# A change to a kernel

A Trainium2 kernel in Tile for eight cores. Each change is traced through the code before it is run; then its result is given, and at the end why.

## The kernel

This version passes the check below.

~~~python
import numpy as np
import concourse.bass as bass
import concourse.tile as tile
from concourse import mybir
AF = mybir.ActivationFunctionType
ALU = mybir.AluOpType
AX = mybir.AxisListType
F32 = mybir.dt.float32
F16 = mybir.dt.float16
BF16 = mybir.dt.bfloat16
I32 = mybir.dt.int32
U32 = mybir.dt.uint32
U16 = mybir.dt.uint16
def input_shard_spec():
    return {"x": (("core_a", "core_b", "hbm"), None, None, None)}
LAYOUT16 = {}
LAYOUT32 = {}
def _consts():
    p = np.arange(128)
    c = p % 32
    b = p // 32
    eye32 = (c[:, None] == c[None, :]).astype(np.float32)
    parts16 = []
    def add16(name, a):
        a = np.asarray(a, np.float32).reshape(128, -1)
        off = sum(q.shape[1] for q in parts16)
        LAYOUT16[name] = (off, a.shape[1])
        parts16.append(a)
    vl = np.zeros((128, 64))
    vh = np.zeros((128, 64))
    for h2 in range(64):
        vl[2 * h2, h2] = vl[2 * h2 + 1, h2] = 0.5
        vh[2 * h2, h2], vh[2 * h2 + 1, h2] = -0.5, 0.5
    add16("VL", vl)
    add16("VH", vh)
    add16("ID", np.eye(128))
    sgn = np.array([[1, -1, -1, 1], [1, -1, 1, -1], [1, 1, -1, -1], [1, 1, 1, 1]], np.float32)
    m1 = np.zeros((128, 128))
    for pb in range(4):
        for pos in range(4):
            for ch in range(32):
                m1[32 * pb + ch, 32 * pos + ch] = 0.5 * sgn[pos, pb]
    add16("M1", m1)
    m3 = np.zeros((128, 4, 128))
    for g in range(4):
        for pos in range(4):
            for ch in range(32):
                m3[32 * g + ch, g, 32 * pos + ch] = 0.5
    add16("M3", m3)
    sel = np.zeros((128, 2, 64))
    for pos in range(4):
        i, j = pos // 2, pos % 2
        for ch in range(32):
            sel[32 * pos + ch, i, 32 * j + ch] = 1
    add16("SEL", sel)
    ca = np.zeros((128, 128))
    ca[p % 32 == 0] = 1
    ca[p % 32 == 1] = 4096
    add16("CA", ca)
    add16("CB", np.full((128, 128), 4096.0))
    add16("CC", np.ones((128, 128)))
    add16("RB", np.full((128, 512), -3072.0))
    add16("RC", np.tile(np.arange(512) / 512.0, (128, 1)))
    k16 = np.concatenate(parts16, 1).astype(np.float16)
    parts32 = []
    def add32(name, a):
        a = np.asarray(a, np.float32).reshape(128, -1)
        off = sum(q.shape[1] for q in parts32)
        LAYOUT32[name] = (off, a.shape[1])
        parts32.append(a)
    add32("A", 0.25 * eye32)
    add32("B", 0.5 * eye32 * (b[:, None] == 0))
    add32("ONES", np.ones((128, 128)))
    add32("NHALF", np.full((128, 128), -0.5))
    add32("eps3", np.full((128, 1), 1e-3))
    add32("pm5", np.full((128, 1), -0.5))
    add32("pp5", np.full((128, 1), 0.5))
    add32("nm2", np.where(b == 0, -2.0, 0.0))
    add32("mhl", np.where(b >= 2, 1.0, 0.0))
    add32("slh", np.where(b < 2, -0.5, 0.5))
    add32("mh", np.where(c == 0, 1.0, 0.0))
    add32("mB", np.where(c == 1, 3072.0, 0.0))
    k32 = np.concatenate(parts32, 1).astype(np.float32)
    return k16, k32
def kernel(tc, ins, outs):
    nc = tc.nc
    PSUM = bass.MemoryType.PSUM
    k16, k32 = _consts()
    d16 = nc.inline_tensor(k16)
    d32 = nc.inline_tensor(k32)
    V, S, G, T = nc.vector, nc.scalar, nc.gpsimd, nc.tensor
    I = {k.replace("L0_conv_", "").replace("L1_conv_", ""): v for k, v in ins.items()}
    mm = T.matmul
    pools = []
    def pool(name, **kw):
        cm = tc.tile_pool(name=name, **kw)
        p = cm.__enter__()
        pools.append(cm)
        return p
    sp = pool("sb", bufs=1)
    dp = pool("db", bufs=2)
    def sb(name, shape, dt):
        return sp.tile(shape, dt, name=name)
    xs = sp.tile([128, 4096], BF16, tag="big0", name="xs")
    xv = I["x"][0].rearrange("h w c -> h (w c)")
    for q in range(4):
        nc.sync.dma_start(xs[:, q * 1024:(q + 1) * 1024], xv[:, q * 1024:(q + 1) * 1024])
    c16 = sb("c16", list(k16.shape), F16)
    nc.scalar.dma_start(c16[:, :384], d16[:, :384])
    c32 = sb("c32", list(k32.shape), F32)
    nc.scalar.dma_start(c32[:], d32[:])
    def K16(n):
        o, l = LAYOUT16[n]
        return c16[:, o:o + l]
    def K32(n):
        o, l = LAYOUT32[n]
        return c32[:, o:o + l]
    w1r = sb("w1r", [128, 38, 32], BF16)
    V.memset(w1r[0:32], 0.0)
    TB = {5: 0, 3: 25, 2: 34}
    for k in (5, 3, 2):
        G.dma_start(w1r[32:128, TB[k]:TB[k] + k * k, :], I["w1%d" % k].rearrange("a b i o -> i (a b) o"))
    vec = sb("vec", [16, 128], BF16)
    names = ["b15", "b13", "b12", "b25", "b23", "b22", "bd1", "bd2", "bd3", "bcb", "bn_gamma", "bn_beta", "bn_mean", "bn_var", "bhf"]
    V.memset(vec[:], 40.0)
    for r, n in enumerate(names):
        eng = (nc.sync, nc.scalar)[r % 2]
        eng.dma_start(vec[r:r + 1, :].rearrange("p (q c) -> p q c", q=4), I[n][:].unsqueeze(0).broadcast_to([4, 32]).unsqueeze(0))
    nc.sync.dma_start(vec[15:16, 32:128], I["bca"][:].unsqueeze(0))
    w2 = sb("w2", [128, 38, 32], BF16)
    wd = sb("wd", [128, 27, 32], BF16)
    wca = sb("wca", [128, 128], BF16)
    V.memset(wca[:, 0:32], 0.0)
    for k in (5, 3, 2):
        for q in range(4):
            (nc.sync, G)[q % 2].dma_start(w2[32 * q:32 * q + 32, TB[k]:TB[k] + k * k, :], I["w2%d" % k].rearrange("a b i o -> i (a b) o"))
    for l in range(3):
        for q in range(4):
            (nc.sync, G)[q % 2].dma_start(wd[32 * q:32 * q + 32, 9 * l:9 * l + 9, :], I["wd%d" % (l + 1)].rearrange("a b i o -> i (a b) o"))
    for q in range(4):
        nc.sync.dma_start(wca[32 * q:32 * q + 32, 32:128], I["wca"][0, 0])
    nc.sync.dma_start(c16[:, 384:], d16[:, 384:])
    wcb = sb("wcb", [128, 9, 32], BF16)
    G.dma_start(wcb[:], I["wcb"].rearrange("a b i o -> i (a b) o"))
    whf = sb("whf", [128, 32], BF16)
    V.memset(whf[0:32], 0.0)
    G.dma_start(whf[32:128], I["whf"][0, 0])
    cbn = sb("cbn", [128, 4, 32], BF16)
    G.dma_start(cbn[:], I["codebook"].rearrange("(k p) c -> p k c", p=128))
    H = sb("H", [128, 68, 68], F16)
    G.memset(H[:], 0.0)
    Y = {k: sb("Y%d" % k, [128, 20, 68], F16) for k in (5, 3, 2)}
    for k in (5, 3, 2):
        G.memset(Y[k][:], 0.0)
    D1 = sb("D1", [128, 8, 4, 68], F16)
    D2 = sb("D2", [128, 20, 68], F16)
    D3 = sb("D3", [128, 8, 4, 68], F16)
    for t in (D1, D2, D3):
        G.memset(t[:], 0.0)
    P = sb("P", [128, 66, 66], F16)
    G.memset(P[:], 0.0)
    lh = sp.tile([128, 64, 2, 32], F16, tag="big1", name="lh")
    xp = xs[:].rearrange("h (w j c) -> h w j c", j=2, c=32)
    for q in range(4):
        sl = slice(16 * q, 16 * q + 16)
        V.tensor_tensor(lh[:, sl, 0, :], xp[:, sl, 0, :], xp[:, sl, 1, :], op=ALU.add)
        V.tensor_tensor(lh[:, sl, 1, :], xp[:, sl, 1, :], xp[:, sl, 0, :], op=ALU.subtract)
    st = sb("st", [128, 8, 6], F32)
    vt = sb("vt", [128, 16], F32)
    with tc.tile_pool(name="ps1", bufs=1, space=PSUM) as pp:
        for q in range(8):
            ps = pp.tile([128, 512], F32, tag="dw", bufs=5, name="dw")
            for w in range(8):
                w2i = 8 * q + w
                for bd in range(4):
                    mm(ps[32 * bd:32 * bd + 32, 64 * w:64 * w + 64], lh[:, w2i, bd // 2, :], K16("VH" if bd % 2 else "VL"),
                       start=(w == 0), stop=(w == 7), skip_group_check=True)
            S.activation(H[:, 2:66, 2 + 8 * q:10 + 8 * q].rearrange("p h w -> p w h"), ps[:].rearrange("p (w h) -> p w h", w=8), AF.Identity)
            V.bn_stats(st[:, q, :], ps[:])
        pv = pp.tile([128, 16], F32, tag="sm", bufs=2, name="pv")
        mm(pv[:], vec[:], K16("ID")[0:16, 0:16], start=True, stop=True)
        V.tensor_copy(vt[:], pv[:])
        mv = sb("mv", [128, 2], F32)
        V.bn_aggr(mv[:], st[:])
        ex = sb("ex", [128, 1], F32)
        V.scalar_tensor_tensor(ex[:], mv[:, 0:1], mv[:, 0:1], mv[:, 1:2], op0=ALU.mult, op1=ALU.add)
        pst = pp.tile([128, 2], F32, tag="sm", bufs=2, name="pst")
        mm(pst[:, 0:1], K32("A"), ex[:], start=True, stop=True, skip_group_check=True)
        mm(pst[:, 1:2], K32("B"), mv[:, 0:1], start=True, stop=True, skip_group_check=True)
        sm = sb("sm", [128, 2], F32)
        V.tensor_copy(sm[:], pst[:])
        vv = sb("vv", [128, 1], F32)
        V.scalar_tensor_tensor(vv[:], sm[:, 1:2], sm[:, 1:2], sm[:, 0:1], op0=ALU.mult, op1=ALU.subtract)
        V.tensor_scalar(vv[:], vv[:], -1.0, 1e-5, op0=ALU.mult, op1=ALU.add)
        rs = sb("rs", [128, 1], F32)
        G.tensor_tensor(rs[:], vv[:], K32("pm5"), op=ALU.pow)
        w1 = sb("w1", [128, 38, 32], F16)
        V.tensor_scalar(w1[:, 0:25], w1r[:, 0:25], rs[:], None, op0=ALU.mult)
        V.tensor_scalar(w1[:, 25:38], w1r[:, 25:38], rs[:], None, op0=ALU.mult)
        cbr = sb("cbr", [128, 4, 4, 32], BF16)
        for q in range(4):
            V.tensor_copy(cbr[:, :, q, :], cbn[:])
        cbe = sb("cbe", [128, 4, 2, 8, 16], BF16)
        for q in range(8):
            G.tensor_copy(cbe[:, :, :, q, :], cbn[:].rearrange("p k (q e) -> p k e q", e=2))
        cbT = sb("cbT", [128, 512], F32)
        cbq = sb("cbq", [128, 512], F32)
        pc = pp.tile([128, 512], F32, tag="sm", bufs=2, name="pc")
        for k in range(4):
            mm(pc[:, 128 * k:128 * k + 128], cbr[:, k].rearrange("p q c -> p (q c)"), K16("ID"), start=(k == 0), stop=(k == 3), skip_group_check=True)
        V.tensor_copy(cbT[:], pc[:])
        V.tensor_tensor(cbq[:], cbT[:], cbT[:], op=ALU.mult)
        tab = sb("tab", [128, 1536, 2], BF16)
        G.memset(tab[:], 0.0)
        for e in range(2):
            pt = pp.tile([128, 512], F32, tag="sm", bufs=2, name="pt")
            for k in range(4):
                mm(pt[:, 128 * k:128 * k + 128], cbe[:, k, e].rearrange("p q c -> p (q c)"), K16("ID"), start=(k == 0), stop=(k == 3), skip_group_check=True)
            V.tensor_copy(tab[:, 512:1024, e], pt[:])
        cmx = sb("cmx", [128, 2], F32)
        pn = pp.tile([128, 512], F32, tag="sm", bufs=2, name="pn")
        mm(pn[:], K32("NHALF")[0:32, :], cbq[0:32, :], start=True, stop=True)
        V.tensor_reduce(cmx[:, 0:1], pn[:], axis=AX.X, op=ALU.min)
        V.tensor_scalar(cmx[:, 0:1], cmx[:, 0:1], -1.0, 1e-30, op0=ALU.mult, op1=ALU.add)
        V.tensor_scalar(cmx[:, 1:2], cmx[:, 0:1], 2.0, None, op0=ALU.mult)
        cm = sb("cm", [128, 1], F32)
        G.tensor_tensor(cm[:], cmx[:, 1:2], K32("pp5"), op=ALU.pow)
    hs = sb("hs", [128, 1], F32)
    V.tensor_scalar(hs[:], sm[:, 1:2], K32("nm2"), rs[:], op0=ALU.mult, op1=ALU.mult)
    hfn = sb("hfn", [128, 64, 64], F16)
    G.tensor_scalar(hfn[:], H[:, 2:66, 2:66], rs[:], hs[:], op0=ALU.mult, op1=ALU.add)
    dg = sb("dg", [128, 1], F32)
    V.tensor_scalar(dg[:], K32("mhl"), rs[:], 1.0, op0=ALU.mult, op1=ALU.add)
    M1s = sb("M1s", [128, 128], F16)
    V.tensor_scalar(M1s[:], K16("M1"), dg[:], None, op0=ALU.mult)
    M2 = sb("M2", [128, 4, 32], F16)
    for q in range(4):
        V.tensor_scalar(M2[:, q, :], whf[:], -0.5 if q < 2 else 0.5, None, op0=ALU.mult)
    bhp = sb("bhp", [128, 1], F32)
    V.tensor_scalar(bhp[:], vt[:, 14:15], K32("slh"), None, op0=ALU.mult)
    bds = sb("bds", [128, 3], F32)
    for l, e in enumerate((3, 5, 7)):
        V.tensor_scalar(bds[:, l:l + 1], vt[:, 6 + l:7 + l], 2.0 ** -e, None, op0=ALU.mult)
    sg = sb("sg", [128, 2], F32)
    vb = sb("vb", [128, 1], F32)
    V.tensor_tensor(vb[:], vt[:, 13:14], K32("eps3"), op=ALU.add)
    G.tensor_tensor(vb[:], vb[:], K32("pm5"), op=ALU.pow)
    V.tensor_tensor(sg[:, 0:1], vb[:], vt[:, 10:11], op=ALU.mult)
    V.tensor_tensor(sg[:, 1:2], vt[:, 9:10], vt[:, 12:13], op=ALU.subtract)
    V.tensor_scalar(sg[:, 1:2], sg[:, 1:2], sg[:, 0:1], vt[:, 11:12], op0=ALU.mult, op1=ALU.add)
    def lrelu(dst, u):
        V.scalar_tensor_tensor(dst, u, 0.3, u, op0=ALU.mult, op1=ALU.max)
    xf = sp.tile([128, 4, 64, 16], F16, tag="big0", name="xf")
    xg = sp.tile([128, 64, 64], F16, tag="big1", name="xg")
    st2 = sb("st2", [128, 8, 6], F32)
    am = sb("am", [128, 8], F32)
    with tc.tile_pool(name="ps2", bufs=1, space=PSUM, reuse_waits="tile") as pp:
        for bi, k in enumerate((5, 3, 2)):
            ps = pp.tile([128, 2, 512], F32, tag="c1", bufs=2, name="c1")
            o = {5: 2, 3: 1, 2: 0}[k]
            for h in range(2):
                for t in range(k * k):
                    dy, dx = t // k - o, t % k - o
                    for g in range(4):
                        r0 = 2 + 16 * g + 8 * h + dy
                        mm(ps[32 * g:32 * g + 32, h, :], w1[:, TB[k] + t, :], H[:, r0:r0 + 8, 2 + dx:66 + dx],
                           start=(t == 0), stop=(t == k * k - 1), skip_group_check=True)
                u = dp.tile([128, 512], F16, tag="u1", name="u1")
                S.activation(u[:], ps[:, h, :], AF.Identity, bias=vt[:, bi:bi + 1])
                lrelu(Y[k][:, 2 + 8 * h:10 + 8 * h, 2:66], u[:].rearrange("p (a b) -> p a b", a=8))
            yk = Y[k]
            for g in range(4):
                if g > 0 and k != 2:
                    G.tensor_copy(yk[32 * g:32 * g + 32, 0:2, 2:66], yk[32 * g - 32:32 * g, 16:18, 2:66])
                if g < 3:
                    G.tensor_copy(yk[32 * g:32 * g + 32, 18:20, 2:66], yk[32 * g + 32:32 * g + 64, 2:4, 2:66])
        acc = sb("acc", [128, 4, 4, 64], F16)
        for bi, k in enumerate((5, 3, 2)):
            pz = pp.tile([128, 4, 512], F32, tag="z", bufs=1, name="z")
            o = {5: 2, 3: 1, 2: 0}[k]
            for t in range(k * k):
                dy, dx = t // k - o, t % k - o
                for c in range(4):
                    for g in range(4):
                        r0 = 2 + 4 * c + dy
                        mm(pz[32 * c:32 * c + 32, g, 0:256], w2[32 * g:32 * g + 32, TB[k] + t, :],
                           Y[k][32 * g:32 * g + 32, r0:r0 + 4, 2 + dx:66 + dx],
                           start=(t == 0), stop=(t == k * k - 1), skip_group_check=True)
            u = dp.tile([128, 4, 4, 64], F16, tag="u2", name="u2")
            S.activation(u[:].rearrange("p a g b -> p g a b"), pz[:, :, 0:256].rearrange("p g (a b) -> p g a b", a=4), AF.Identity, bias=vt[:, 3 + bi:4 + bi])
            if bi == 0:
                lrelu(acc[:], u[:])
            else:
                v = dp.tile([128, 4, 4, 64], F16, tag="v2", name="v2")
                lrelu(v[:], u[:])
                if bi == 1:
                    V.tensor_tensor(acc[:], acc[:], v[:], op=ALU.add)
                else:
                    V.tensor_tensor(D1[:, 2:6, :, 2:66].rearrange("p a g b -> p (a g) b"), acc[:].rearrange("p a g b -> p (a g) b"), v[:].rearrange("p a g b -> p (a g) b"), op=ALU.add)
        def halo_q(D):
            for c in range(4):
                e0, e1 = (V, G)[c % 2], (G, V)[c % 2]
                if c > 0:
                    e0.tensor_copy(D[32 * c:32 * c + 32, 0:2, :, 2:66].rearrange("p a g b -> p (a g) b"), D[32 * c - 32:32 * c, 4:6, :, 2:66].rearrange("p a g b -> p (a g) b"))
                else:
                    e0.tensor_copy(D[0:32, 0:2, 1:4, 2:66], D[96:128, 4:6, 0:3, 2:66])
                if c < 3:
                    e1.tensor_copy(D[32 * c:32 * c + 32, 6:8, :, 2:66].rearrange("p a g b -> p (a g) b"), D[32 * c + 32:32 * c + 64, 2:4, :, 2:66].rearrange("p a g b -> p (a g) b"))
                else:
                    e1.tensor_copy(D[96:128, 6:8, 0:3, 2:66], D[0:32, 2:4, 1:4, 2:66])
        def halo_g(D):
            for g in range(4):
                if g > 0:
                    V.tensor_copy(D[32 * g:32 * g + 32, 0:2, 2:66], D[32 * g - 32:32 * g, 16:18, 2:66])
                if g < 3:
                    G.tensor_copy(D[32 * g:32 * g + 32, 18:20, 2:66], D[32 * g + 32:32 * g + 64, 2:4, 2:66])
        def dil(l, src, quarter):
            pz = pp.tile([128, 4, 512], F32, tag="z", bufs=1, name="z")
            for t in range(9):
                dy, dx = 2 * (t // 3 - 1), 2 * (t % 3 - 1)
                for a in range(4):
                    for b in range(4):
                        if quarter:
                            rhs = src[32 * b:32 * b + 32, 2 + dy:6 + dy, a, 2 + dx:66 + dx]
                        else:
                            rhs = src[32 * b:32 * b + 32, 2 + 4 * a + dy:6 + 4 * a + dy, 2 + dx:66 + dx]
                        mm(pz[32 * a:32 * a + 32, b, 0:256], wd[32 * b:32 * b + 32, 9 * l + t, :], rhs,
                           start=(t == 0), stop=(t == 8), skip_group_check=True)
            sc = (2.0 ** -3, 2.0 ** -2, 2.0 ** -2)[l]
            if quarter:
                u = dp.tile([128, 4, 256], F16, tag="u3", name="u3")
                S.activation(u[:], pz[:, :, 0:256], AF.Identity, bias=bds[:, l:l + 1], scale=sc)
            else:
                u = dp.tile([128, 4, 4, 64], F16, tag="u2", name="u2")
                S.activation(u[:].rearrange("p a g b -> p g a b"), pz[:, :, 0:256].rearrange("p g (a b) -> p g a b", a=4), AF.Identity, bias=bds[:, l:l + 1], scale=sc)
            return u
        halo_q(D1)
        u = dil(0, D1, True)
        lrelu(D2[:, 2:18, 2:66], u[:].rearrange("p g (a b) -> p (g a) b", a=4))
        halo_g(D2)
        u = dil(1, D2, False)
        lrelu(D3[:, 2:6, :, 2:66].rearrange("p a g b -> p (a g) b"), u[:].rearrange("p a g b -> p (a g) b"))
        halo_q(D3)
        u = dil(2, D3, True)
        d3 = sb("d3", [128, 1024], F16)
        lrelu(d3[:], u[:].rearrange("p g n -> p (g n)"))
        S.preload_act_table(AF.Sigmoid)
        for h in range(2):
            pz = pp.tile([128, 4, 512], F32, tag="z", bufs=1, name="z")
            for g in range(4):
                mm(pz[:, g, :], wca[32 * g:32 * g + 32, :], d3[32 * g:32 * g + 32, 512 * h:512 * h + 512], start=True, stop=True)
            al = dp.tile([128, 4, 512], F16, tag="al", name="al")
            for g2 in range(2):
                S.activation(al[:, 2 * g2:2 * g2 + 2], pz[:, 2 * g2:2 * g2 + 2, :], AF.Sigmoid, bias=vt[:, 15:16], scale=2.0 ** 7)
            for g in range(4):
                r0 = 16 * g + 8 * h
                V.tensor_tensor(P[:, 1 + r0:9 + r0, 1:65], al[:, g].rearrange("p (a b) -> p a b", a=8), hfn[:, r0:r0 + 8, :], op=ALU.mult)
        pc = pp.tile([128, 2, 512], F32, tag="c1", bufs=2, name="c1")
        pL = sb("pL", [128, 1024], F16)
        for h in range(2):
            for t in range(9):
                dy, dx = t // 3 - 1, t % 3 - 1
                for g in range(4):
                    r0 = 1 + 16 * g + 8 * h + dy
                    mm(pc[32 * g:32 * g + 32, h, :], wcb[:, t, :], P[:, r0:r0 + 8, 1 + dx:65 + dx],
                       start=(t == 0), stop=(t == 8), skip_group_check=True)
            S.activation(pL[:, 512 * h:512 * h + 512], pc[:, h, :], AF.Silu, bias=sg[:, 1:2], scale=sg[:, 0:1])
        m3 = K16("M3").rearrange("p (g n) -> p g n", g=4)
        for h in range(2):
            for g in range(4):
                r0 = 16 * g + 8 * h
                ps = pp.tile([128, 512], F32, tag="c1", bufs=2, name="x1")
                mm(ps[:], M1s[:], H[:, 2 + r0:10 + r0, 2:66], start=True, stop=False)
                mm(ps[:], M2[:].rearrange("p q c -> p (q c)"), P[:, 1 + r0:9 + r0, 1:65], start=False, stop=False)
                mm(ps[:], m3[:, g, :], pL[:, 512 * h:512 * h + 512], start=False, stop=True)
                S.activation(xf[:, g, :, 8 * h:8 * h + 8].rearrange("p w h -> p h w"), ps[:].rearrange("p (h w) -> p h w", h=8), AF.Identity, bias=bhp[:])
                S.activation(xg[:, :, r0:r0 + 8].rearrange("p w h -> p h w"), ps[:].rearrange("p (h w) -> p h w", h=8), AF.Identity, bias=bhp[:])
                q = 4 * h + g
                V.bn_stats(st2[:, q, :], xf[:, g, :, 8 * h:8 * h + 8])
                V.tensor_reduce(am[:, q:q + 1], xf[:, g, :, 8 * h:8 * h + 8], axis=AX.XY, op=ALU.max, apply_absolute_value=True)
    with tc.tile_pool(name="ps3", bufs=1, space=PSUM, reuse_waits="tile") as pp:
        mv2 = sb("mv2", [128, 3], F32)
        V.bn_aggr(mv2[:, 0:2], st2[:])
        V.scalar_tensor_tensor(mv2[:, 1:2], mv2[:, 0:1], mv2[:, 0:1], mv2[:, 1:2], op0=ALU.mult, op1=ALU.add)
        V.tensor_reduce(mv2[:, 2:3], am[:], axis=AX.X, op=ALU.max)
        pst = pp.tile([128, 2], F32, tag="po", bufs=2, name="pst2")
        mm(pst[:], K32("A"), mv2[:, 0:2], start=True, stop=True)
        s2 = sb("s2", [128, 2], F32)
        V.tensor_copy(s2[:], pst[:])
        v2 = sb("v2s", [128, 1], F32)
        V.scalar_tensor_tensor(v2[:], s2[:, 0:1], s2[:, 0:1], s2[:, 1:2], op0=ALU.mult, op1=ALU.subtract)
        V.tensor_scalar(v2[:], v2[:], -1.0, 1e-5, op0=ALU.mult, op1=ALU.add)
        rs2 = sb("rs2", [128, 1], F32)
        G.tensor_tensor(rs2[:], v2[:], K32("pm5"), op=ALU.pow)
        nm = sb("nm", [128, 1], F32)
        V.tensor_scalar(nm[:], s2[:, 0:1], -1.0, None, op0=ALU.mult)
        ab = sb("ab", [128, 2], F32)
        V.tensor_tensor(ab[:, 0:1], nm[:], s2[:, 0:1], op=ALU.max)
        V.tensor_tensor(ab[:, 0:1], ab[:, 0:1], mv2[:, 2:3], op=ALU.add)
        V.tensor_scalar(ab[:, 0:1], ab[:, 0:1], rs2[:], None, op0=ALU.mult)
        V.tensor_tensor(ab[:, 1:2], ab[:, 0:1], ab[:, 0:1], op=ALU.mult)
        pr = pp.tile([128, 1], F32, tag="po", bufs=2, name="pr")
        mm(pr[:], K32("ONES"), ab[:, 1:2], start=True, stop=True)
        r2 = sb("r2", [128, 1], F32)
        V.tensor_copy(r2[:], pr[:])
        G.tensor_tensor(r2[:], r2[:], K32("pp5"), op=ALU.pow)
        sc = sb("sc", [128, 1], F32)
        V.tensor_scalar(sc[:], r2[:], cm[:], cmx[:, 0:1], op0=ALU.mult, op1=ALU.add)
        V.reciprocal(sc[:], sc[:])
        V.tensor_scalar(sc[:], sc[:], 32000.0, None, op0=ALU.mult)
        nv = sb("nv", [128, 1], F32)
        V.tensor_scalar(nv[:], nm[:], rs2[:], None, op0=ALU.mult)
        L1 = sb("L1", [32, 128], F32)
        V.tensor_scalar(L1[:], K32("ONES")[0:32, :], nv[0:32], None, op0=ALU.mult)
        pb = pp.tile([128, 512], F32, tag="po", bufs=2, name="pb")
        mm(pb[:], K32("NHALF")[0:32, :], cbq[0:32, :], start=True, stop=False)
        mm(pb[:], L1[:], cbT[0:32, :], start=False, stop=True)
        mhs = sb("mhs", [128, 1], F32)
        V.tensor_tensor(mhs[:], K32("mh"), sc[:], op=ALU.mult)
        rA = sb("rA", [128, 512], F16)
        V.tensor_scalar(rA[:], pb[:], mhs[:], K32("mB"), op0=ALU.mult, op1=ALU.add)
        rc = sb("rc", [128, 1], F32)
        V.tensor_tensor(rc[:], rs2[:], sc[:], op=ALU.mult)
        cbs = sb("cbs", [128, 512], F16)
        V.tensor_scalar(cbs[:], cbT[:], rc[:], None, op0=ALU.mult)
        ident = K16("ID")
        sel = K16("SEL").rearrange("p (i n) -> p i n", i=2)
        ixs = [sb("ix%d" % i, [128, 17], U16) for i in range(2)]
        for t in ixs:
            V.memset(t[:], 512)
        evs = [sb("ev%d" % w, [128, 8, 512], BF16) for w in range(8)]
        obs = [sb("ob%d" % w, [128, 512], BF16) for w in range(8)]
        ov = outs[0].rearrange("r (h i) w c -> i h r (w c)", i=2)
        with tc.collective(replica_groups=[list(range(8))], shared_outs=[e[:] for e in evs], sems=8) as cc:
            for W in range(8):
                key = dp.tile([128, 16], F32, tag="key", name="key")
                for s4 in range(4):
                    scs = [pp.tile([128, 2, 512], F32, tag="sc", bufs=3, name="sc") for _ in range(2)]
                    for step in range(4):
                        for pos in range(4):
                            q = 32 * pos
                            out = scs[pos // 2][:, pos % 2, :]
                            if step == 0:
                                mm(out, xf[q:q + 32, s4, 8 * W:8 * W + 8, :].rearrange("p w h -> p (w h)"), cbs[q:q + 32, :], start=True, stop=False)
                            elif step == 1:
                                mm(out, K16("CA")[q:q + 2, :], rA[q:q + 2, :], start=False, stop=False)
                            elif step == 2:
                                mm(out, K16("CB")[q:q + 1, :], K16("RB")[q:q + 1, :], start=False, stop=False)
                            else:
                                mm(out, K16("CC")[q:q + 1, :], K16("RC")[q:q + 1, :], start=False, stop=True)
                    for i in range(2):
                        V.tensor_reduce(key[:].rearrange("p (j i s) -> p i s j", j=2, i=2)[:, i, s4, :], scs[i][:], axis=AX.X, op=ALU.max)
                ki = dp.tile([128, 16], I32, tag="ki", name="ki")
                V.tensor_scalar(ki[:], key[:], 512.0, None, op0=ALU.mult)
                ix = ixs[W % 2]
                V.tensor_scalar(ix[:, 0:16], ki[:].bitcast(U16).rearrange("p (n e) -> p n e", e=2)[:, :, 0], 511, 512, op0=ALU.bitwise_and, op1=ALU.bitwise_or)
                gt = dp.tile([128, 257], U32, tag="gt", name="gt")
                G.indirect_copy(gt[:], tab[:].rearrange("p n e -> p (n e)").bitcast(U32), ix[:], i_know_this_is_slow=True)
                po = pp.tile([128, 512], F32, tag="po", bufs=2, name="po")
                for g in range(8):
                    for i in range(2):
                        mm(po[64 * i:64 * i + 64, 64 * g:64 * g + 64], xg[:, 8 * W + g, :], sel[:, i, :],
                           start=(g == 0), stop=False, skip_group_check=True)
                gb = gt[:].bitcast(BF16)[:, 0:512].rearrange("p (j n e) -> p j n e", j=2, e=2)
                pov = po[:].rearrange("p (g j q e) -> p j e g q", g=8, j=2, e=2)
                for j in range(2):
                    for e in range(2):
                        mm(pov[:, j, e], gb[:, j, :, e], ident, start=False, stop=(j == 1 and e == 1), skip_group_check=True)
                S.activation(obs[W][:], po[:], AF.Identity)
                cc.remote_dma_broadcast_einops(evs[W][:], obs[W][:], remote_sem=cc.sems[W], repeat="R p f -> S p R f")
            for W in range(8):
                cc.wait_inc(cc.sems[W], 16, acquire=[evs[W][:]])
                for i in range(2):
                    (nc.sync, nc.scalar)[i].dma_start(ov[i][:, :, 512 * W:512 * W + 512], evs[W][64 * i:64 * i + 64])
    for cm_ in reversed(pools):
        cm_.__exit__(None, None, None)
~~~

## The check

Each version is built for the chip and then run in the instruction-level simulator with its race detector on. The run must end, and the outputs must be finite and agree with the reference within bounds. A version can fail by a data race, a semaphore race, a deadlock, NaN or inf, wrong values, a read of memory that it has not written, or a refusal by the build. The simulator fills memory that was never written with NaN and refuses most reads of bytes that still belong to an earlier tile. Tile gives a tile its slot at its first write; tiles of one tag take their slots in the order in which the code first writes them, while other ready work may be reordered; a deadlock over slots is found when the kernel is built.

## Change 1, to the kernel above

~~~diff
--- before.py
+++ after.py
@@ -60,7 +60,7 @@
     add16("CB", np.full((128, 128), 4096.0))
     add16("CC", np.ones((128, 128)))
     add16("RB", np.full((128, 512), -3072.0))
-    add16("RC", np.tile(np.arange(512) / 512.0, (128, 1)))
+    add16("RC", np.tile(np.where(np.arange(512) < 256, np.arange(512) / 512.0, 0.5), (128, 1)))
     k16 = np.concatenate(parts16, 1).astype(np.float16)
     parts32 = []
     def add32(name, a):
@@ -103,62 +103,73 @@
         return sp.tile(shape, dt, name=name)
     xs = sp.tile([128, 4096], BF16, tag="big0", name="xs")
     xv = I["x"][0].rearrange("h w c -> h (w c)")
-    for q in range(4):
-        nc.sync.dma_start(xs[:, q * 1024:(q + 1) * 1024], xv[:, q * 1024:(q + 1) * 1024])
     c16 = sb("c16", list(k16.shape), F16)
-    nc.scalar.dma_start(c16[:, :384], d16[:, :384])
     c32 = sb("c32", list(k32.shape), F32)
-    nc.scalar.dma_start(c32[:], d32[:])
     def K16(n):
         o, l = LAYOUT16[n]
         return c16[:, o:o + l]
     def K32(n):
         o, l = LAYOUT32[n]
         return c32[:, o:o + l]
+    TB = {5: 0, 3: 25, 2: 34}
     w1r = sb("w1r", [128, 38, 32], BF16)
-    V.memset(w1r[0:32], 0.0)
-    TB = {5: 0, 3: 25, 2: 34}
-    for k in (5, 3, 2):
-        G.dma_start(w1r[32:128, TB[k]:TB[k] + k * k, :], I["w1%d" % k].rearrange("a b i o -> i (a b) o"))
     vec = sb("vec", [16, 128], BF16)
-    names = ["b15", "b13", "b12", "b25", "b23", "b22", "bd1", "bd2", "bd3", "bcb", "bn_gamma", "bn_beta", "bn_mean", "bn_var", "bhf"]
-    V.memset(vec[:], 40.0)
-    for r, n in enumerate(names):
-        eng = (nc.sync, nc.scalar)[r % 2]
-        eng.dma_start(vec[r:r + 1, :].rearrange("p (q c) -> p q c", q=4), I[n][:].unsqueeze(0).broadcast_to([4, 32]).unsqueeze(0))
-    nc.sync.dma_start(vec[15:16, 32:128], I["bca"][:].unsqueeze(0))
     w2 = sb("w2", [128, 38, 32], BF16)
     wd = sb("wd", [128, 27, 32], BF16)
     wca = sb("wca", [128, 128], BF16)
+    wcb = sb("wcb", [128, 9, 32], BF16)
+    whf = sb("whf", [128, 32], BF16)
+    cbn = sb("cbn", [128, 4, 32], BF16)
+    V.memset(vec[:], 40.0)
+    V.memset(w1r[0:32], 0.0)
     V.memset(wca[:, 0:32], 0.0)
+    V.memset(whf[0:32], 0.0)
+    nc.sync.dma_start(xs[:, 0:1024], xv[:, 0:1024])
+    nc.scalar.dma_start(c16[:, :128], d16[:, :128])
+    nc.scalar.dma_start(xs[:, 1024:2048], xv[:, 1024:2048])
+    nc.sync.dma_start(xs[:, 2048:3072], xv[:, 2048:3072])
+    nc.scalar.dma_start(xs[:, 3072:4096], xv[:, 3072:4096])
+    nc.scalar.dma_start(c32[:], d32[:])
+    for k in (5, 3, 2):
+        nc.sync.dma_start(w1r[32:128, TB[k]:TB[k] + k * k, :], I["w1%d" % k].rearrange("a b i o -> i (a b) o"))
+    names = ["b15", "b13", "b12", "b25", "b23", "b22", "bd1", "bd2", "bd3", "bcb", "bn_gamma", "bn_beta", "bn_mean", "bn_var", "bhf"]
+    for r, n in enumerate(names):
+        nc.sync.dma_start(vec[r:r + 1, :].rearrange("p (q c) -> p q c", q=4), I[n][:].unsqueeze(0).broadcast_to([4, 32]).unsqueeze(0))
+    nc.sync.dma_start(vec[15:16, 32:128], I["bca"][:].unsqueeze(0))
+    nc.sync.dma_start(c16[:, 128:], d16[:, 128:])
+    nc.sync.dma_start(cbn[:], I["codebook"].rearrange("(k p) c -> p k c", p=128))
     for k in (5, 3, 2):
         for q in range(4):
-            (nc.sync, G)[q % 2].dma_start(w2[32 * q:32 * q + 32, TB[k]:TB[k] + k * k, :], I["w2%d" % k].rearrange("a b i o -> i (a b) o"))
+            nc.sync.dma_start(w2[32 * q:32 * q + 32, TB[k]:TB[k] + k * k, :], I["w2%d" % k].rearrange("a b i o -> i (a b) o"))
     for l in range(3):
         for q in range(4):
-            (nc.sync, G)[q % 2].dma_start(wd[32 * q:32 * q + 32, 9 * l:9 * l + 9, :], I["wd%d" % (l + 1)].rearrange("a b i o -> i (a b) o"))
+            nc.sync.dma_start(wd[32 * q:32 * q + 32, 9 * l:9 * l + 9, :], I["wd%d" % (l + 1)].rearrange("a b i o -> i (a b) o"))
     for q in range(4):
         nc.sync.dma_start(wca[32 * q:32 * q + 32, 32:128], I["wca"][0, 0])
-    nc.sync.dma_start(c16[:, 384:], d16[:, 384:])
-    wcb = sb("wcb", [128, 9, 32], BF16)
-    G.dma_start(wcb[:], I["wcb"].rearrange("a b i o -> i (a b) o"))
-    whf = sb("whf", [128, 32], BF16)
-    V.memset(whf[0:32], 0.0)
-    G.dma_start(whf[32:128], I["whf"][0, 0])
-    cbn = sb("cbn", [128, 4, 32], BF16)
-    G.dma_start(cbn[:], I["codebook"].rearrange("(k p) c -> p k c", p=128))
+    nc.sync.dma_start(wcb[:], I["wcb"].rearrange("a b i o -> i (a b) o"))
+    nc.sync.dma_start(whf[32:128], I["whf"][0, 0])
+    def border(eng, t, p):
+        R, C = t.shape[-2], t.shape[-1]
+        eng.memset(t[:, 0:p, :], 0.0)
+        eng.memset(t[:, R - p:R, :], 0.0)
+        eng.memset(t[:, p:R - p, 0:p], 0.0)
+        eng.memset(t[:, p:R - p, C - p:C], 0.0)
     H = sb("H", [128, 68, 68], F16)
-    G.memset(H[:], 0.0)
+    border(G, H, 2)
     Y = {k: sb("Y%d" % k, [128, 20, 68], F16) for k in (5, 3, 2)}
     for k in (5, 3, 2):
-        G.memset(Y[k][:], 0.0)
+        border(G, Y[k], 2)
     D1 = sb("D1", [128, 8, 4, 68], F16)
     D2 = sb("D2", [128, 20, 68], F16)
     D3 = sb("D3", [128, 8, 4, 68], F16)
-    for t in (D1, D2, D3):
-        G.memset(t[:], 0.0)
+    border(G, D2, 2)
+    for t in (D1, D3):
+        G.memset(t[:, 0:2], 0.0)
+        G.memset(t[:, 6:8], 0.0)
+        G.memset(t[:, :, :, 0:2], 0.0)
+        G.memset(t[:, :, :, 66:68], 0.0)
     P = sb("P", [128, 66, 66], F16)
-    G.memset(P[:], 0.0)
+    border(G, P, 1)
     lh = sp.tile([128, 64, 2, 32], F16, tag="big1", name="lh")
     xp = xs[:].rearrange("h (w j c) -> h w j c", j=2, c=32)
     for q in range(4):
@@ -210,8 +221,10 @@
             mm(pc[:, 128 * k:128 * k + 128], cbr[:, k].rearrange("p q c -> p (q c)"), K16("ID"), start=(k == 0), stop=(k == 3), skip_group_check=True)
         V.tensor_copy(cbT[:], pc[:])
         V.tensor_tensor(cbq[:], cbT[:], cbT[:], op=ALU.mult)
+        V.tensor_tensor(cbT[:, 256:], cbT[:, 256:], cbT[:, :256], op=ALU.subtract)
         tab = sb("tab", [128, 1536, 2], BF16)
-        G.memset(tab[:], 0.0)
+        G.memset(tab[:, 0:512], 0.0)
+        G.memset(tab[:, 1024:1536], 0.0)
         for e in range(2):
             pt = pp.tile([128, 512], F32, tag="sm", bufs=2, name="pt")
             for k in range(4):
@@ -225,6 +238,7 @@
         V.tensor_scalar(cmx[:, 1:2], cmx[:, 0:1], 2.0, None, op0=ALU.mult)
         cm = sb("cm", [128, 1], F32)
         G.tensor_tensor(cm[:], cmx[:, 1:2], K32("pp5"), op=ALU.pow)
+        V.tensor_tensor(cbq[:, 256:], cbq[:, 256:], cbq[:, :256], op=ALU.subtract)
     hs = sb("hs", [128, 1], F32)
     V.tensor_scalar(hs[:], sm[:, 1:2], K32("nm2"), rs[:], op0=ALU.mult, op1=ALU.mult)
     hfn = sb("hfn", [128, 64, 64], F16)
@@ -431,46 +445,65 @@
         evs = [sb("ev%d" % w, [128, 8, 512], BF16) for w in range(8)]
         obs = [sb("ob%d" % w, [128, 512], BF16) for w in range(8)]
         ov = outs[0].rearrange("r (h i) w c -> i h r (w c)", i=2)
+        junk = sb("junk", [128, 256], BF16)
+        gts = {}
+        def scores(W, s4, key):
+            scs = [pp.tile([128, 2, 512], F32, tag="sc", bufs=3, name="sc") for _ in range(2)]
+            for step in range(4):
+                for pos in range(4):
+                    q = 32 * pos
+                    out = scs[pos // 2][:, pos % 2, :]
+                    if step == 0:
+                        mm(out, xf[q:q + 32, s4, 8 * W:8 * W + 8, :].rearrange("p w h -> p (w h)"), cbs[q:q + 32, :], start=True, stop=False)
+                    elif step == 1:
+                        mm(out, K16("CA")[q:q + 2, :], rA[q:q + 2, :], start=False, stop=False)
+                    elif step == 2:
+                        mm(out, K16("CB")[q:q + 1, :], K16("RB")[q:q + 1, :], start=False, stop=False)
+                    else:
+                        mm(out, K16("CC")[q:q + 1, :], K16("RC")[q:q + 1, :], start=False, stop=True)
+            for i in range(2):
+                rl = dp.tile([128, 2, 256], F32, tag="rl", bufs=3, name="rl")
+                S.activation(rl[:], scs[i][:, :, 256:512], AF.Relu)
+                for j in range(2):
+                    kc = 8 * j + 4 * i + s4
+                    V.tensor_tensor_reduce(junk[:], scs[i][:, j, 0:256], rl[:, j], 1.0, -1e9, ALU.add, ALU.max, key[:, kc:kc + 1])
+        def gather(W, key):
+            ki = dp.tile([128, 16], I32, tag="ki", name="ki")
+            V.tensor_scalar(ki[:], key[:], 512.0, None, op0=ALU.mult)
+            ix = ixs[W % 2]
+            V.tensor_scalar(ix[:, 0:16], ki[:].bitcast(U16).rearrange("p (n e) -> p n e", e=2)[:, :, 0], 511, 512, op0=ALU.bitwise_and, op1=ALU.bitwise_or)
+            gt = dp.tile([128, 257], U32, tag="gt", name="gt")
+            G.indirect_copy(gt[:], tab[:].rearrange("p n e -> p (n e)").bitcast(U32), ix[:], i_know_this_is_slow=True)
+            gts[W] = gt
+        def emit(W, cc):
+            po = pp.tile([128, 512], F32, tag="po", bufs=2, name="po")
+            for g in range(8):
+                for i in range(2):
+                    mm(po[64 * i:64 * i + 64, 64 * g:64 * g + 64], xg[:, 8 * W + g, :], sel[:, i, :],
+                       start=(g == 0), stop=False, skip_group_check=True)
+            gb = gts[W][:].bitcast(BF16)[:, 0:512].rearrange("p (j n e) -> p j n e", j=2, e=2)
+            pov = po[:].rearrange("p (g j q e) -> p j e g q", g=8, j=2, e=2)
+            for j in range(2):
+                for e in range(2):
+                    mm(pov[:, j, e], gb[:, j, :, e], ident, start=False, stop=(j == 1 and e == 1), skip_group_check=True)
+            S.activation(obs[W][:], po[:], AF.Identity)
+            cc.remote_dma_broadcast_einops(evs[W][:], obs[W][:], remote_sem=cc.sems[W], repeat="R p f -> S p R f")
+        def store(W, cc):
+            cc.wait_inc(cc.sems[W], 16, acquire=[evs[W][:]])
+            for i in range(2):
+                nc.sync.dma_start(ov[i][:, :, 512 * W:512 * W + 512], evs[W][64 * i:64 * i + 64])
         with tc.collective(replica_groups=[list(range(8))], shared_outs=[e[:] for e in evs], sems=8) as cc:
             for W in range(8):
                 key = dp.tile([128, 16], F32, tag="key", name="key")
                 for s4 in range(4):
-                    scs = [pp.tile([128, 2, 512], F32, tag="sc", bufs=3, name="sc") for _ in range(2)]
-                    for step in range(4):
-                        for pos in range(4):
-                            q = 32 * pos
-                            out = scs[pos // 2][:, pos % 2, :]
-                            if step == 0:
-                                mm(out, xf[q:q + 32, s4, 8 * W:8 * W + 8, :].rearrange("p w h -> p (w h)"), cbs[q:q + 32, :], start=True, stop=False)
-                            elif step == 1:
-                                mm(out, K16("CA")[q:q + 2, :], rA[q:q + 2, :], start=False, stop=False)
-                            elif step == 2:
-                                mm(out, K16("CB")[q:q + 1, :], K16("RB")[q:q + 1, :], start=False, stop=False)
-                            else:
-                                mm(out, K16("CC")[q:q + 1, :], K16("RC")[q:q + 1, :], start=False, stop=True)
-                    for i in range(2):
-                        V.tensor_reduce(key[:].rearrange("p (j i s) -> p i s j", j=2, i=2)[:, i, s4, :], scs[i][:], axis=AX.X, op=ALU.max)
-                ki = dp.tile([128, 16], I32, tag="ki", name="ki")
-                V.tensor_scalar(ki[:], key[:], 512.0, None, op0=ALU.mult)
-                ix = ixs[W % 2]
-                V.tensor_scalar(ix[:, 0:16], ki[:].bitcast(U16).rearrange("p (n e) -> p n e", e=2)[:, :, 0], 511, 512, op0=ALU.bitwise_and, op1=ALU.bitwise_or)
-                gt = dp.tile([128, 257], U32, tag="gt", name="gt")
-                G.indirect_copy(gt[:], tab[:].rearrange("p n e -> p (n e)").bitcast(U32), ix[:], i_know_this_is_slow=True)
-                po = pp.tile([128, 512], F32, tag="po", bufs=2, name="po")
-                for g in range(8):
-                    for i in range(2):
-                        mm(po[64 * i:64 * i + 64, 64 * g:64 * g + 64], xg[:, 8 * W + g, :], sel[:, i, :],
-                           start=(g == 0), stop=False, skip_group_check=True)
-                gb = gt[:].bitcast(BF16)[:, 0:512].rearrange("p (j n e) -> p j n e", j=2, e=2)
-                pov = po[:].rearrange("p (g j q e) -> p j e g q", g=8, j=2, e=2)
-                for j in range(2):
-                    for e in range(2):
-                        mm(pov[:, j, e], gb[:, j, :, e], ident, start=False, stop=(j == 1 and e == 1), skip_group_check=True)
-                S.activation(obs[W][:], po[:], AF.Identity)
-                cc.remote_dma_broadcast_einops(evs[W][:], obs[W][:], remote_sem=cc.sems[W], repeat="R p f -> S p R f")
-            for W in range(8):
-                cc.wait_inc(cc.sems[W], 16, acquire=[evs[W][:]])
-                for i in range(2):
-                    (nc.sync, nc.scalar)[i].dma_start(ov[i][:, :, 512 * W:512 * W + 512], evs[W][64 * i:64 * i + 64])
+                    scores(W, s4, key)
+                    if s4 == 2 and W > 0:
+                        emit(W - 1, cc)
+                gather(W, key)
+                if W > 1:
+                    store(W - 2, cc)
+            emit(7, cc)
+            store(6, cc)
+            store(7, cc)
     for cm_ in reversed(pools):
         cm_.__exit__(None, None, None)
~~~

### Trace

1. Hunks in order.
 - `RC` becomes j/512 for j<256 and 0.5 for j≥256.
 - Loads are reordered over sync and scalar. `c16` is split at 128, and the memsets of `w1r`, `vec`, `wca`, `whf` are grouped ahead of the loads.
 - `border` replaces whole memsets of `H`, `Y`, `D2`, `P`; `D1` and `D3` get four slab memsets each.
 - `cbT[:, 256:]` and `cbq[:, 256:]` become differences; `tab` is zeroed only in 0:512 and 1024:1536.
 - New `junk` and tag `rl` (bufs=3). The max becomes ACT Relu plus `tensor_tensor_reduce`.
 - Emission is one W late and stores two W late, with both stores on sync.

2. Loads. Does a memset land after a load? `V.memset(vec[:], 40.0)` precedes the row DMAs in the code, so the overlap gives load-after-memset order. `w1r[0:32]` and `w1r[32:128]` are disjoint, as are the `wca` columns 0:32 and 32:128 and the `whf` rows. `VL` and `VH` take 64+64=128 columns, exactly the first `c16` piece; `ID` starts at 128 in the second. The four `xs` pieces cover 4096. Closed.

3. Is a cast moved off GpSimd? The Trainium skill's DMA page ties casting to SWDGE. `w2` and `wd` already went half through sync into BF16 tiles, so those are BF16 sources. `w1*`, `wcb`, `whf` and the codebook went only through G, and their dtype is not printed. `x`, all biases, `wca`, `w2` and `wd` load uncast on hardware queues, so one common dtype is what the lines suggest; a small doubt remains.

4. Borders. `H` has R=C=68, p=2: rows 0:2 and 66:68, then columns 0:2 and 66:68 of rows 2:66. The interior `H[:, 2:66, 2+8q:10+8q]`, q=0..7, covers 2:66. The largest tap row start is 2+48+8+2=60, ending at 67, which is zeroed. `Y`: rows 0:2 and 18:20 are zeroed, the interior 2:18 by 2:66 is written by two halves, and halo copies overwrite after. `D2` is the same. `D1`/`D3`: rows 0:2 and 6:8 full, columns 0:2 and 66:68 on every row; `[:, 2:6, :, 2:66]` is written by `V.tensor_tensor` for `D1` and by lrelu for `D3`. For c=0, `halo_q` leaves sub-row 0 of rows 0:2, which the slab zeroed. `P` 66×66, p=1: the interior 1:65 is covered by r0=16g+8h. No byte is unwritten.

5. `tab`. The copies to `tab[:, 512:1024, e]` for e=0,1 fill the middle, both halves. Indices are `(ki & 511) | 512`, so 512..1023, and column 16 holds 512. All 1536 entries are written before `indirect_copy`.

6. Order of differences. `cbq` is squared from raw `cbT`; only then is `cbT[:, 256:]` reduced. `pn` reads raw `cbq`, and the subtraction of `cbq` comes after that matmul in program order, so the bound `cmx` stays that of raw norms. In-place writes cover 256: and the second input is :256, so only same-element overlap exists. `pt` reads `cbe`, not `cbT`. Closed.

7. Does the algebra give the same argmax? For j<256 the PSUM value is A=int(a_j)+j/512. For j+256 it is D=int(a_{j+256}−a_j)+0.5, because scores, `pb` (linear in `cbq` and `cbT`) and `cbs` are all differences there, while `mB` and `RB` still give +12582912 and −12582912. Relu(D) is zero for integer ≤−1 and n+0.5 for n≥0. So A+relu(D) is either int+j/512 or int+(j+256)/512: the right index bits. Double rounding costs at most about one unit in a scale of 32000, comparable with the old rounding. |D| reaches about 64000, far below 2^22, so integer rounding holds.

8. Precision. `key` of 32000 with 9 fraction bits needs 24 bits: exact in fp32. `rl` is F32. `rA` in F16: the bias part is within the bound 32000, and its row 1 stays 3072. `cbs` is at most 64000·rs2/r2, with r2 a norm over 128 partitions, so thousands at most. No overflow. `junk` is BF16, but `key[:, kc:kc+1]` is F32; would the maximum see rounded values? The skill's VectorE page gives fp32 internal compute, and the accumulator is a separate output, so rounding touches only `junk`.

9. Legality of the new reduce. in0 `scs[i][:, j, 0:256]` is PSUM and in1 `rl[:, j]` is SBUF: one PSUM tensor input, which the skill's PSUM page allows. Two SBUF inputs in different quadrants do not occur. The seed −1e9 lies below every key. Argument order is positional (1.0, −1e9, add, max), consistent with scale, initial value, ops, accumulator; the signature is not printed.

10. Key columns. The old view "(j i s)" has strides 8, 4, 1; the new `kc = 8*j+4*i+s4` matches, with i=pos//2 and j=pos%2. For j, i, s4 all 16 columns are written before `ki`.

11. PSUM. `sc` 3×2 banks plus `po` 2 gives 8. Do ACT and V read one bank together? V needs `rl`, which ACT finishes first, and Tile orders same-bank pairs anyway. Slots: the first pair takes slots 0,1; the next takes 2 and then 0, freed after both V reads of `scs[0]`; those reads need only `rl` and `key`. No cycle.

12. Space in bytes. `sb` tiles through `lh`: 68872. `w1`, `cbr`, `cbe`, `cbT`, `cbq`, `tab`, `hfn`, `M1s`, `M2`: 24448, making 93320. `acc`, `pL`, `d3`, `rA`, `cbs`, `L1`: 8704, making 102024. `evs` 65536 and `obs` 8192: 175752. `dp` u1, u2, v2, u3, al: 22528, making 198280. key, ki, gt: 2368. `P` padding 24 and small tiles 1376: 202048. New: `junk` 512, `rl` 6144: 208704. The limit is about 208 KiB, so about 4,100 remain.

13. Pipeline. W=0: scores, gather(0). W=1: emit(0) after s4=2, gather(1). W=2: emit(1), gather(2), store(0). W=7: emit(6), gather(7), store(5); then emit(7), store(6), store(7). `gt` has two slots and `gts[W-1]` is read before gt W+1 reuses its slot. `ixs` and `key` alternate likewise. Every W is emitted and stored once.

14. Can waits between emissions lock cores? store(W−2) waits for sems[W−2]≥16, fed by every core's emit(W−2), which on each core precedes it in the code by a full W. By induction from emit(0), which follows no store's wait, each of those waits is met. Each W has its own semaphore and `evs` tile, so no increment meets another wait. `acquire=[evs[W][:]]` still precedes both reads. The engine that waits is not printed, but any one leaves earlier emissions issued.

15. Weighing. No fault is found. Softer points are the unprinted dtype of G-only inputs, the reduce's accumulator, and the about 4,100 spare bytes. The riskiest new access is `tensor_tensor_reduce` into `key`, closed by its F32 output and step 7's exact fractions. The forecast is a pass.

Verdict before the run: it passes the check (chance of passing: 82 in 100).

### Result

The version passed the check.

## Why change 1 passed

A near version read memory that it had not written, or went out of bounds:

~~~text
concourse.bass_interp.WorkerFailure: Worker process crashed during simulation: 1 (exit code 1), 2 (exit code 1), 3 (exit code 1), 4 (exit code 1), 5 (exit code 1), 6 (exit code 1), 7 (exit code 1), 8 (exit code 1)
Worker 1 raised RuntimeError: Attempt to read data for sbuf tensor tab_552 (id: 38) accessed memory that's partially uninitialized
(The other workers' errors are in this exception's `raised`, and on stderr.)
~~~

From that version to this one:

~~~diff
--- before.py
+++ after.py
@@ -224,4 +224,6 @@
         V.tensor_tensor(cbT[:, 256:], cbT[:, 256:], cbT[:, :256], op=ALU.subtract)
         tab = sb("tab", [128, 1536, 2], BF16)
+        G.memset(tab[:, 0:512], 0.0)
+        G.memset(tab[:, 1024:1536], 0.0)
         for e in range(2):
             pt = pp.tile([128, 512], F32, tag="sm", bufs=2, name="pt")
~~~

The easiest place to break was the narrowed zeroing of `tab`. The earlier kernel ran `G.memset(tab[:], 0.0)`. The change keeps `G.memset(tab[:, 0:512], 0.0)` and `G.memset(tab[:, 1024:1536], 0.0)`, and `V.tensor_copy(tab[:, 512:1024, e], pt[:])` for e=0 and 1 fills both halves of the middle entries. Together they write all 1536 entries.

The indices in `ix` are `(ki & 511) | 512`, or 512 in column 16, so they select only entries 512 to 1023. Index range alone would therefore suggest that the outer thirds are dead. The near version lacks just the two memsets, and its run stopped with "Attempt to read data for sbuf tensor tab_552 (id: 38) accessed memory that's partially uninitialized". The message does not name the instruction. The likely one is `G.indirect_copy`, the only printed reader of `tab`, whose source operand is the whole table.

The rule comes from the check and the message: in this kernel, bytes in an SBUF operand that an instruction reads must have been written, whether or not an index selects them. The same rule governs the `border` calls, whose bands and interior writes together cover `H`, `Y`, `D2` and `P`. The difference form of the scores is sound for the argmax: a positive difference adds n+0.5, so the fraction still encodes j or j+256.

On a chip. No chip run of this version is shown, and a pass in the simulator leaves that open.

The trace in hindsight. The forecast was right. Step 5 decided it: it counted all 1536 `tab` entries as written before `indirect_copy`.

Step 14 has false words. "precedes it in the code by a full W" does not hold for the last stores: `emit(7, cc)`, `store(6, cc)` and `store(7, cc)` follow one another, so emit(7) is only one store ahead of store(7). "The engine that waits is not printed" is also wrong: `wait_inc` holds no engine, and what waits for the count is the two store DMAs that read `evs[W]`, which are printed on `nc.sync`.

Step 3 rested on unprinted input dtypes and step 9 on an unprinted signature. The pass settles that the build accepts both and that the space fits.

To carry over. When a whole-tile memset is narrowed, check that the remaining memsets and writes cover every byte of each later operand, including the table handed to `indirect_copy`, and not just the entries its indices can select.
